# A change to a kernel

A Trainium2 kernel in Tile for eight cores. Each change is traced through the code before it is run; then its result is given, and at the end why.

## The inputs

From the reference program:

~~~python
kernel_name = 'mk_pixart_seq_d1_seqx_r2_67aa4b'
~~~

The reference program's inputs, by name, type and shape, before any split over the cores:

~~~text
x: bfloat16 [16, 1024, 512]
ctx_1024: bfloat16 [16, 64, 512]
cond_1024: bfloat16 [16, 512]
L0_xcond_Wq: bfloat16 [512, 512]
L0_xcond_bq: bfloat16 [512]
L0_xcond_Wkv: bfloat16 [512, 1024]
L0_xcond_bkv: bfloat16 [1024]
L0_xcond_Wp: bfloat16 [512, 512]
L0_xcond_bp: bfloat16 [512]
L0_xcond_Wss_q: bfloat16 [512, 1024]
L0_xcond_bss_q: bfloat16 [1024]
L0_xcond_Wss_kv: bfloat16 [512, 1024]
L0_xcond_bss_kv: bfloat16 [1024]
~~~

## The kernel

This version passes the check below.

~~~python
from concourse import mybir, bass
from concourse.libnrt import PhysicalAddress, fabric_of
from concourse.kernels.custom_comms.mesh import tile_mesh_allgather_device
from concourse.masks import make_identity
BF = mybir.dt.bfloat16
F32 = mybir.dt.float32
ALL = ("core_a", "core_b", "hbm")
ACTF = mybir.ActivationFunctionType
ALU = mybir.AluOpType
ENG = mybir.EngineType
CHUNKS = [[(0, 0, 2)], [(0, 2, 4)], [(0, 6, 2), (1, 0, 2)], [(1, 2, 4)], [(1, 6, 2)]]
NF = [sum(n for _, _, n in ch) for ch in CHUNKS]
NCH = len(CHUNKS)
SAFE = 1e30
def input_shard_spec():
    return {"x": (ALL, None, None), "ctx_1024": (ALL, None, None),
            "L0_xcond_Wss_q": (None, ALL), "L0_xcond_Wss_kv": (None, ALL),
            "L0_xcond_bss_q": (ALL,), "L0_xcond_bss_kv": (ALL,)}
def address(arm, rank):
    lg = arm.logical - arm.logical % 8 + rank
    for pnc in range(8):
        pa = PhysicalAddress(node_id=arm.pa.node_id, rid=arm.pa.rid, pnc=pnc)
        if pa.to_logical() == lg:
            return pa
    raise AssertionError("no such rank")
def engines(src, dst):
    return fabric_of("TRN2").reachable_engines(src.rid, src.pnc // 2, dst.rid, dst.pnc // 2)
GRAINS = [(0, 0, 1), (0, 1, 1)] + [(c, f, 2) for c in range(1, NCH - 1) for f in (0, 2)] + [(NCH - 1, 0, 1), (NCH - 1, 1, 1)]
def place(c, f):
    for b, f0, n in CHUNKS[c]:
        if f < n:
            return b, f0 + f
        f -= n
ORDER = [
    "S1 V0 X T0 T1 T2 T3 A0 Q0 A1 q1 n P0 Q2 P1 q3 x N0 V1",
    "S1 T0 T1 T2 T3 S2 A0 n S3 Q0 A1 A2 q1 A3 q2 Q3 N0 P0 P1 x",
    "S1 T0 T1 T2 T3 S2 A0 p2 n S3 Q0 A1 p3 A2 q1 A3 q2 Q3 N0 P0 P1 x",
    "S1 T0 T1 T2 T3 S2 A0 p2 S3 Q0 A1 p3 A2 q1 A3 q2 Q3 N0 P0 P1",
    "S1 p2 A0 A1 p3 w12 P0 P1",
]
def dview(t, b, f, n):
    return t[b, :, :].rearrange("(p f) d -> p f d", p=128)[:, f:f + n]
def kernel(tc, ins, outs):
    nc = tc.nc
    out = outs[0]
    x, ctx, cond = ins["x"], ins["ctx_1024"], ins["cond_1024"]
    W = {k[9:]: v for k, v in ins.items() if k.startswith("L0_xcond_")}
    SC = 1.0 / (32.0 ** 0.5)
    RG = [list(range(8))]
    with tc.sbuf_pool(name="const", bufs=1) as cp, \
         tc.sbuf_pool(name="work", bufs=2) as wk, \
         tc.sbuf_pool(name="small", bufs=2) as sm, \
         tc.psum_pool(name="ps_mm", bufs=2) as pmm, \
         tc.psum_pool(name="ps_s", bufs=1) as pss, \
         tc.psum_pool(name="ps_o", bufs=2) as pso:
        land = [cp.tile([128, 7, n, 512], BF, name=f"land{i}") for i, (c, f, n) in enumerate(GRAINS)]
        xt = [cp.tile([128, NF[c], 512], BF, name=f"x{c}") for c in range(NCH)]
        wq = cp.tile([128, 4, 512], BF, name="wq")
        wk_ = cp.tile([128, 4, 512], BF, name="wk_")
        wv = cp.tile([128, 4, 512], BF, name="wv")
        wp = cp.tile([128, 4, 512], BF, name="wp")
        kT = cp.tile([128, 4, 2, 64], BF, name="kT")
        vd = [cp.tile([128, 512], BF, name=f"v{b}") for b in range(2)]
        ident = cp.tile([128, 128], BF, name="ident")
        ones = cp.tile([128, 32], BF, name="ones")
        bcol = cp.tile([128, 8], F32, name="bcol")
        bpb = cp.tile([128, 512], BF, name="bpb")
        bvb = cp.tile([128, 512], BF, name="bvb")
        eps = cp.tile([128, 1], F32, name="eps")
        cs = cp.tile([16, 512], BF, name="cs")
        wss = [cp.tile([128, 4, 128], BF, name=f"wss{i}") for i in range(2)]
        bss = cp.tile([128, 2], BF, name="bss")
        brow = cp.tile([8, 128], BF, name="brow")
        cx = cp.tile([128, 512], BF, name="cx")
        mine = cp.tile([128, 2, 16], F32, name="mine")
        every = cp.tile([128, 8, 2, 16], F32, name="every")
        ss = cp.tile([128, 8, 2, 2], F32, name="ss")
        sums = cp.tile([128, NCH, 2, 4], F32, name="sums")
        okay = cp.tile([128, 8], BF, name="okay")
        okays = cp.tile([128, 8, 8], BF, name="okays")
        def load_x(c, lo, n):
            return nc.sync.dma_start(out=xt[c][:, lo:lo + n], in_=dview(x, *place(c, lo), n))
        pid = nc.vector.partition_id()
        table = nc.scalar.preload_act_table_set("natural_log_exp_and_others")
        nc.sync.dma_start(out=cs[:], in_=cond[:, :])
        for i, n in enumerate(("Wss_kv", "Wss_q")):
            nc.sync.dma_start(out=wss[i][:], in_=W[n][:, :].rearrange("(p k) n -> p k n", k=4))
        load_x(0, 0, 2)
        nc.sync.dma_start(out=cx[:], in_=ctx[:, :, :].rearrange("b k d -> (b k) d"))
        with tc.issue_after(table.ins):
            nc.scalar.dma_start(out=bss[:, 0:1], in_=W["bss_kv"][:].rearrange("(p o) -> p o", o=1))
            nc.scalar.dma_start(out=bss[:, 1:2], in_=W["bss_q"][:].rearrange("(p o) -> p o", o=1))
            nc.scalar.dma_start(out=brow[0:4], in_=W["bq"][:].rearrange("(r p) -> r p", p=128))
            nc.scalar.dma_start(out=brow[4:8], in_=W["bkv"][0:512].rearrange("(r p) -> r p", p=128))
        make_identity(nc, ident[:])
        nc.vector.memset(ones[:], 1.0)
        nc.vector.memset(eps[:], 1e-5)
        nc.gpsimd.memset(sums[:], 0.0)
        def rstd(o, v):
            nc.scalar.activation(o, v, ACTF.Ln, bias=eps[:])
            nc.scalar.activation(o, o, ACTF.Exp, scale=-0.5)
        def warm(n):
            t = pso.tile([128, 512], F32, name="warm", tag="oz")
            for i in range(n):
                nc.tensor.matmul(t[:, 0:128], ident[:], ident[:], start=True, stop=True)
        def softmax_is_safe(cc):
            good = sm.tile([128, NCH * 8], F32, name="good", bufs=1)
            count = sm.tile([128, 1], F32, name="count", bufs=1)
            nc.vector.tensor_scalar(good[:], sums[:].rearrange("p c i u -> p (c i u)"), SAFE, 0.0, ALU.is_le, ALU.add, accum_out=count[:])
            nc.vector.tensor_copy(okay[:], count[:].broadcast_to([128, 8]))
            cc.remote_dma_broadcast_einops(okays[:], okay[:], remote_sem=cc.sems[len(GRAINS)], repeat="R p f -> S p R f",
                                           local_sem=cc.sems[len(GRAINS) + 1])
            cc.wait_inc(cc.sems[len(GRAINS)], 16, acquire=[okays[:]])
            cc.wait_inc(cc.sems[len(GRAINS) + 1], nc.gpsimd.remote_dma_broadcast_local_sem_inc, acquire_for_writing=[okay[:]],
                        block_collective=True)
        def all_safe():
            tot = pso.tile([128, 8], F32, name="tot", tag="oz")
            nc.tensor.matmul(tot[0:32], ones[:], okays[:, :, 0], start=True, stop=True)
            one = sm.tile([1, 1], F32, name="one", bufs=1)
            nc.vector.tensor_reduce(one[:], tot[0:1], mybir.AxisListType.X, ALU.add)
            flag = sm.tile([1, 1], mybir.dt.int32, name="flag", bufs=1)
            nc.vector.tensor_copy(flag[:], one[:])
            return nc.values_load(flag[0:1, 0:1])
        def with_true_max():
            half = nc.dram_tensor("redone", [2, 1024, 512], BF)
            full = nc.dram_tensor("redone_all", [16, 1024, 512], BF)
            for c in range(NCH):
                xf = xt[c]
                for f in range(0, NF[c], 2):
                    load_x(c, f, 2)
                n = Norm(c)
                n.stats(*range(NF[c]))
                n.rstd(0, NF[c])
                n.apply(*range(NF[c]))
                xT = wk.tile([128, 4, 512], BF, name="xT", bufs=1)
                qT = wk.tile([128, 4, 512], BF, name="qT")
                onT = wk.tile([128, 4, 512], BF, name="onT")
                transposes(c, n.xn, xT, 0, 1, 2, 3)
                for g in range(4):
                    qproj(c, xT, qT, g)
                for f in range(NF[c]):
                    b = place(c, f)[0]
                    rows = slice(f * 128, f * 128 + 128)
                    o = pso.tile([128, 2, 512], F32, name="o", tag="oz")
                    for jp in range(2):
                        S = pss.tile([128, 2, 512], F32, name="Sq", tag="S")
                        for g in range(4):
                            for ji in range(2):
                                j = 2 * jp + ji
                                nc.tensor.matmul(S[:, ji, g * 64:g * 64 + 64], qT[32 * j:32 * j + 32, g, rows], kT[32 * j:32 * j + 32, g, b],
                                                 start=True, stop=True, tile_position=(32 * j, 0))
                        Sv = S[:, :, 0:256].rearrange("p a (g k) -> p a g k", k=64)
                        m = sm.tile([128, 2, 4], F32, name="m", bufs=1)
                        z = sm.tile([128, 2, 4], F32, name="z", bufs=1)
                        e = sm.tile([128, 2, 4, 64], F32, name="e", bufs=1)
                        p = sm.tile([128, 2, 4, 64], BF, name="p", bufs=1)
                        pT = sm.tile([128, 2, 2, 128], BF, name="pT", bufs=1)
                        nc.vector.tensor_reduce(m[:], Sv, mybir.AxisListType.X, ALU.max)
                        for a in range(2):
                            nc.vector.tensor_tensor(e[:, a], Sv[:, a], m[:, a].unsqueeze(2).broadcast_to([128, 4, 64]), ALU.subtract)
                        nc.scalar.activation(e[:], e[:], ACTF.Exp, scale=SC)
                        nc.vector.tensor_reduce(z[:], e[:], mybir.AxisListType.X, ALU.add)
                        nc.vector.reciprocal(z[:], z[:])
                        for a in range(2):
                            nc.vector.tensor_tensor(p[:, a], e[:, a], z[:, a].unsqueeze(2).broadcast_to([128, 4, 64]), ALU.mult)
                        tp = pmm.tile([128, 2, 2, 128], BF, name="pt", tag="mm")
                        for ji in range(2):
                            for gp in range(2):
                                nc.tensor.transpose(tp[:, ji, gp], p[:, ji, 2 * gp:2 * gp + 2].rearrange("p a k -> p (a k)"), ident[:])
                        nc.vector.tensor_copy(pT[:], tp[:])
                        for ji in range(2):
                            j = 2 * jp + ji
                            for gp in range(2):
                                for gi in range(2):
                                    hd = (2 * gp + gi) * 4 + j
                                    nc.tensor.matmul(o[32 * j:32 * j + 32, gi, gp * 128:gp * 128 + 128],
                                                     vd[b][64 * gi:64 * gi + 64, hd * 32:hd * 32 + 32], pT[64 * gi:64 * gi + 64, ji, gp],
                                                     start=True, stop=True, tile_position=(64 * gi, 32 * j))
                    for gi in range(2):
                        nc.vector.tensor_copy(onT[:].rearrange("p (gp gi) n -> p gi gp n", gi=2)[:, gi, :, rows],
                                              o[:, gi, 0:256].rearrange("p (gp n) -> p gp n", gp=2))
                project(c, onT, *range(NF[c]))
                for f in range(0, NF[c], 2):
                    nc.sync.dma_start(out=dview(half, *place(c, f), 2), in_=xf[:, f:f + 2])
            tile_mesh_allgather_device(tc, full[:, :, :], half[:, :, :], replica_groups=RG)
            nc.sync.dma_start(out=out[:, :, :], in_=full[:, :, :])
        class Norm:
            def __init__(self, c):
                self.c = c
                self.st = sm.tile([128, 4, 6], F32, name="lst")
                self.mv = sm.tile([128, 4, 2], F32, name="lmv")
                self.rs = sm.tile([128, 4], F32, name="lrs")
                self.xn = wk.tile([128, 4, 512], BF, name="xn")
            def stats(self, *fs):
                for f in fs:
                    nc.vector.bn_stats(self.st[:, f], xt[self.c][:, f])
                for f in fs:
                    nc.vector.bn_aggr(self.mv[:, f], self.st[:, f])
            def rstd(self, lo, hi):
                rstd(self.rs[:, lo:hi], self.mv[:, lo:hi, 1])
            def apply(self, *fs):
                for f in fs:
                    nc.vector.tensor_scalar(self.xn[:, f], xt[self.c][:, f], self.mv[:, f, 0:1], self.rs[:, f:f + 1], ALU.subtract, ALU.mult)
                    nc.gpsimd.tensor_tensor(xt[self.c][:, f], xt[self.c][:, f], bpb[:], ALU.add)
        def transposes(c, xn, xT, *ks, act=()):
            for k in ks:
                tp = pmm.tile([128, 512], BF, name="tp", tag="mm")
                for f in range(NF[c]):
                    nc.tensor.transpose(tp[:, f * 128:(f + 1) * 128], xn[:, f, k * 128:(k + 1) * 128], ident[:])
                at = 0
                for b, _, n in CHUNKS[c]:
                    o, i = xT[:, k, at:at + n * 128], tp[:, at:at + n * 128]
                    s, t = ss[:, k, 1, b:b + 1], ss[:, 4 + k, 1, b:b + 1]
                    at += n * 128
                    if k in act:
                        nc.scalar.activation(o, i, ACTF.Identity, bias=t, scale=s)
                    else:
                        nc.vector.tensor_scalar(o, i, s, t, ALU.mult, ALU.add)
        def qproj(c, xT, qT, g, dve=False):
            n = NF[c] * 128
            pq = pmm.tile([128, 512], F32, name="pq", tag="mm")
            for k in range(4):
                nc.tensor.matmul(pq[:, 0:n], wq[:, k, g * 128:(g + 1) * 128], xT[:, k, 0:n], start=(k == 0), stop=(k == 3))
            if dve:
                return nc.vector.tensor_scalar(qT[:, g, 0:n], pq[:, 0:n], bcol[:, g:g + 1], None, ALU.add)
            else:
                return nc.scalar.activation(qT[:, g, 0:n], pq[:, 0:n], ACTF.Identity, bias=bcol[:, g:g + 1])
        def scores(c, qT, E, u):
            w = NF[c] * 64
            ng, jp = 512 // w, u % 2
            S = pss.tile([128, 2, 512], F32, name="S")
            for gi in range(ng):
                g = u // 2 * ng + gi
                for h in range(2):
                    b = place(c, h * NF[c] // 2)[0]
                    for j in (2 * jp, 2 * jp + 1):
                        nc.tensor.matmul(S[64 * h:64 * h + 64, j % 2, gi * w:gi * w + w], kT[32 * j:32 * j + 32, g, b],
                                         qT[32 * j:32 * j + 32, g, w * h:w * h + w],
                                         start=True, stop=True, tile_position=(32 * j, 64 * h))
            E[u] = wk.tile([128, 2, 512], BF, name=f"E{u}", bufs=1)
            nc.scalar.activation(E[u][:].rearrange("p a n -> p (a n)"), S[:].rearrange("p a n -> p (a n)"), ACTF.Exp, scale=SC,
                                 accum_out=sums[:, c, 0, u:u + 1])
        def attend(c, E, onT, a):
            w = NF[c] * 64
            ng, ns = 256 // w, 512 // w
            oz = pso.tile([128, 2, 512], F32, name="oz")
            for z in (1, 0):
                for gi in range(ng):
                    g = a * ng + gi
                    for j in range(4):
                        for h in range(2):
                            b = place(c, h * NF[c] // 2)[0]
                            hd = g * 4 + j
                            lhs = ones[64 * h:64 * h + 64, :] if z else vd[b][64 * h:64 * h + 64, hd * 32:hd * 32 + 32]
                            nc.tensor.matmul(oz[32 * j:32 * j + 32, h, z * 256 + gi * w:z * 256 + gi * w + w], lhs,
                                             E[2 * (g // ns) + j // 2][64 * h:64 * h + 64, j % 2, g % ns * w:g % ns * w + w],
                                             start=True, stop=True, tile_position=(64 * h, 32 * j))
            rz = sm.tile([128, 2, 256], F32, name="rz")
            nc.scalar.activation(rz[:], oz[:, :, 256:512], ACTF.Ln)
            nc.scalar.activation(rz[:], rz[:], ACTF.Exp, scale=-1.0, accum_out=sums[:, c, 1, a:a + 1])
            split = "p h (g n) -> p h g n"
            return nc.vector.tensor_tensor(onT[:, a * ng:a * ng + ng, 0:2 * w].rearrange("p g (h n) -> p h g n", h=2),
                                           oz[:, :, 0:256].rearrange(split, g=ng), rz[:].rearrange(split, g=ng), ALU.mult)
        def project(c, onT, *fs):
            for f in fs:
                po = pmm.tile([128, 512], F32, name="po", tag="mm")
                for g in range(4):
                    nc.tensor.matmul(po[:], onT[:, g, f * 128:(f + 1) * 128], wp[:, g], start=(g == 0), stop=(g == 3))
                nc.vector.tensor_tensor(xt[c][:, f], po[:], xt[c][:, f], ALU.add)
        def send(cc, i):
            c, lo, n = GRAINS[i]
            b, f = place(c, lo)
            for arm in tc.SwitchCoreId([ENG.Pool, ENG.SP], n=128):
                r = arm.logical % 8
                own = xt[c][:, lo:lo + n]
                if r == 0:
                    if i == 0:
                        cc.wait_entry_barrier(synchronizes=[l[:] for l in land])
                    nc.sync.dma_start(out=dview(out, b, f, n), in_=own)
                    cnt = sum(engines(address(arm, s), arm.pa).bit_count() for s in range(1, 8))
                    cc.wait_inc(cc.sems[i], cnt, acquire=[land[i][:]])
                    for s in range(1, 8):
                        nc.sync.dma_start(out=dview(out, 2 * s + b, f, n), in_=land[i][:, s - 1])
                else:
                    pa = address(arm, 0)
                    cc.remote_dma(land[i][:, r - 1], own, remote_sem=cc.sems[i], pid=pa.pnc, routing_id=pa.rid,
                                  dma_engine_mask=engines(arm.pa, pa))
        with tc.manual_schedule(engines={ENG.PE, ENG.Activation, ENG.DVE}):
            n0 = Norm(0)
            with tc.collective(replica_groups=RG, shared_outs=[every[:]], sems=2) as cc:
                recv, sent = cc.sems
                tcn = pmm.tile([128, 4, 16], BF, name="tcn", tag="mm")
                for k in range(4):
                    nc.tensor.transpose(tcn[:, k], cs[:].rearrange("b (p k) -> b k p", k=4)[:, k], ident[0:16, 0:16])
                sg = sm.tile([128, 4, 16], F32, name="sg", bufs=1)
                sil = sm.tile([128, 4, 16], BF, name="sil", bufs=1)
                nc.scalar.activation(sg[:], tcn[:], ACTF.Exp, scale=-1.0)
                nc.scalar.activation(sg[:], sg[:], ACTF.Ln, bias=1.0)
                nc.scalar.activation(sg[:], sg[:], ACTF.Exp, scale=-1.0)
                nc.vector.tensor_tensor(sil[:], tcn[:], sg[:], ALU.mult)
                pst = pmm.tile([128, 2, 16], F32, name="pst", tag="mm")
                for i in range(2):
                    for k in range(4):
                        nc.tensor.matmul(pst[:, i], wss[i][:, k], sil[:, k], start=(k == 0), stop=(k == 3))
                done = nc.vector.tensor_tensor(mine[:], pst[:], bss[:].unsqueeze(2).broadcast_to([128, 2, 16]), ALU.add)
                cc.remote_dma_broadcast_einops(every[:].rearrange("p r i b -> p r (i b)"), mine[:].rearrange("p i b -> p (i b)"),
                                               remote_sem=recv, repeat="R p f -> S p R f", local_sem=sent)
                cc.wait_inc(recv, 16, acquire=[every[:]])
                cc.wait_inc(sent, nc.gpsimd.remote_dma_broadcast_local_sem_inc, acquire_for_writing=[mine[:]], block_collective=True)
                first = nc.sync.dma_start(out=wq[:], in_=W["Wq"][:, :].rearrange("(k p) n -> p k n", p=128))
                tc.add_manual_dep(first.ins, done.ins.name, mybir.DependencyInfo(mybir.DependencyClass.Sync, mybir.DependencyReason.DATA),
                                  reason="loads behind the exchange")
                with tc.issue_after(first.ins):
                    nc.sync.dma_start(out=wk_[:], in_=W["Wkv"][:, 0:512].rearrange("(k p) n -> p k n", p=128))
                    nc.sync.dma_start(out=wv[:], in_=W["Wkv"][:, 512:1024].rearrange("(k p) n -> p k n", p=128))
                    load_x(1, 0, 2)
                    load_x(1, 2, 2)
                    nc.sync.dma_start(out=bvb[:], in_=W["bkv"][512:1024].partition_broadcast(128))
                    nc.sync.dma_start(out=wp[:], in_=W["Wp"][:, :].rearrange("(k p) n -> p k n", p=128))
                    nc.sync.dma_start(out=bpb[:], in_=W["bp"][:].partition_broadcast(128))
                    for c in range(2, NCH):
                        for f in range(0, NF[c], 2):
                            load_x(c, f, 2)
            st = sm.tile([128, 6], F32, name="st", bufs=1)
            mv = sm.tile([128, 2], F32, name="mv", bufs=1)
            rs = sm.tile([128, 1], F32, name="rs", bufs=1)
            nm = sm.tile([128, 1], F32, name="nm", bufs=1)
            cn = sm.tile([128, 512], BF, name="cn", bufs=1)
            n0.stats(0, 1)
            n0.rstd(0, 2)
            warm(25)
            nc.vector.bn_stats(st[:], cx[:])
            nc.vector.bn_aggr(mv[:], st[:])
            rstd(rs[:], mv[:, 1:2])
            nc.vector.tensor_copy(ss[:], every[:, :, :, bass.ds(pid * 2, 2)])
            nc.vector.tensor_scalar(ss[:, 0:4], ss[:, 0:4], 1.0, None, ALU.add)
            skv, tkv = sm.tile([128, 8], F32, name="skv", bufs=1), sm.tile([128, 8], F32, name="tkv", bufs=1)
            nc.vector.tensor_copy(skv[:].rearrange("p (k b) -> p k b", b=2), ss[:, 0:4, 0])
            nc.vector.tensor_copy(tkv[:].rearrange("p (k b) -> p k b", b=2), ss[:, 4:8, 0])
            nc.vector.scalar_tensor_tensor(nm[:], mv[:, 0:1], -1.0, rs[:], ALU.mult, ALU.mult)
            nc.scalar.activation(cn[:], cx[:], ACTF.Identity, bias=nm[:], scale=rs[:])
            tcx = pss.tile([128, 4, 2, 64], BF, name="tcx", tag="S")
            for k in range(4):
                nc.tensor.transpose(tcx[:, k].rearrange("p b n -> p (b n)"), cn[:, k * 128:(k + 1) * 128], ident[:])
            n0.apply(0, 1)
            tb = pmm.tile([128, 8], BF, name="tb", tag="mm")
            nc.tensor.transpose(tb[:], brow[:], ident[0:8, 0:8])
            warm(12)
            xkf = sm.tile([128, 8, 64], F32, name="xkf", bufs=1)
            xkT = sm.tile([128, 4, 2, 64], BF, name="xkT", bufs=1)
            flat = "p k b n -> p (k b) n"
            nc.vector.tensor_copy(bcol[:], tb[:])
            nc.vector.tensor_tensor(xkf[:], tcx[:].rearrange(flat), skv[:].unsqueeze(2).broadcast_to([128, 8, 64]), ALU.mult)
            xT = wk.tile([128, 4, 512], BF, name="xT", bufs=1)
            transposes(0, n0.xn, xT, 0, 1, act=(0, 2))
            nc.vector.tensor_tensor(xkT[:].rearrange(flat), xkf[:], tkv[:].unsqueeze(2).broadcast_to([128, 8, 64]), ALU.add)
            transposes(0, n0.xn, xT, 2, 3, act=(0, 2))
            pk = pso.tile([128, 4, 2, 64], F32, name="pk", tag="oz")
            for g in range(4):
                for k in range(4):
                    nc.tensor.matmul(pk[:, g], wk_[:, k, g * 128:(g + 1) * 128], xkT[:, k], start=(k == 0), stop=(k == 3))
            qT = wk.tile([128, 4, 512], BF, name="qT")
            nc.vector.tensor_tensor(kT[:].rearrange("p g b n -> p g (b n)"), pk[:].rearrange("p g b n -> p g (b n)"),
                                    bcol[:, 4:8].unsqueeze(2).broadcast_to([128, 4, 128]), ALU.add)
            for g in range(3):
                qproj(0, xT, qT, g, dve=g == 1)
            last = qproj(0, xT, qT, 3, dve=True)
            E = {}
        with tc.manual_schedule(engines={ENG.PE}):
            scores(0, qT, E, 0)
            def values(b):
                pv = pso.tile([128, 512], F32, name="pv", tag="oz")
                for k in range(4):
                    for t in range(2):
                        nc.tensor.matmul(pv[64 * t:64 * t + 64], xkT[:, k, b], wv[:, k], start=(k == 0), stop=(k == 3),
                                         tile_position=(0, 64 * t))
                nc.vector.tensor_tensor(vd[b][:], pv[:], bvb[:], ALU.add)
            n = Norm(1)
            with tc.issue_after(last.ins):
                n.stats(0, 1, 2, 3)
            n.rstd(0, 4)
            norms = {1: n}
            with tc.collective(replica_groups=RG, shared_outs=[l[:] for l in land] + [okays[:]], sems=len(GRAINS) + 2) as cc:
                left = {i: n for i, (c, lo, n) in enumerate(GRAINS)}
                prev = None
                def proj(c, onT, f):
                    project(c, onT, f)
                    for i, (gc, lo, n) in enumerate(GRAINS):
                        if gc == c and lo <= f < lo + n:
                            left[i] -= 1
                            if not left[i]:
                                send(cc, i)
                for c in range(NCH):
                    onT = wk.tile([128, 4, 512], BF, name="onT")
                    if c + 1 < NCH:
                        nx = norms[c + 1]
                        xT = wk.tile([128, 4, 512], BF, name="xT", bufs=1)
                        qN = wk.tile([128, 4, 512], BF, name="qT")
                    for op in ORDER[c].split():
                        op, i = op[0], int(op[1:] or 0)
                        if op == "S":
                            scores(c, qT, E, i)
                        elif op == "A":
                            m = attend(c, E, onT, i)
                            if c == NCH - 1 and i == 1:
                                softmax_is_safe(cc)
                        elif op == "P":
                            proj(c, onT, i)
                        elif op == "p":
                            proj(c - 1, prev, i)
                        elif op == "T":
                            transposes(c + 1, nx.xn, xT, i)
                        elif op in "Qq":
                            qproj(c + 1, xT, qN, i, dve=op == "q")
                        elif op == "N":
                            scores(c + 1, qN, E, i)
                        elif op == "V":
                            values(i)
                        elif op == "X":
                            nx.apply(*range(NF[c + 1]))
                        elif op == "n":
                            norms[c + 2] = n = Norm(c + 2)
                            with tc.issue_after(m.ins):
                                n.stats(*range(NF[c + 2]))
                            n.rstd(0, NF[c + 2])
                        elif op == "x":
                            n.apply(*range(NF[c + 2]))
                        elif op == "w":
                            warm(i)
                    prev, qT = onT, qN
        safe = all_safe()
        with tc.If(safe != 8 * 128 * NCH * 8):
            with_true_max()
~~~

## The check

Each version is built for the chip and then run in the instruction-level simulator with its race detector on. The run must end, and the outputs must be finite and agree with the reference within bounds. A version can fail by a data race, a semaphore race, a deadlock, NaN or inf, wrong values, a read of memory that it has not written, or a refusal by the build. The simulator fills memory that was never written with NaN and refuses most reads of bytes that still belong to an earlier tile. Tile gives a tile its slot at its first write; tiles of one tag take their slots in the order in which the code first writes them, while other ready work may be reordered; a deadlock over slots is found when the kernel is built.

## Change 1, to the kernel above

~~~diff
--- before.py
+++ after.py
@@ -32,7 +32,7 @@
             return b, f0 + f
         f -= n
 ORDER = [
-    "S1 V0 X T0 T1 T2 T3 A0 Q0 A1 q1 n P0 Q2 P1 q3 x N0 V1",
+    "S1 V0 A0 A1 X T0 T1 T2 T3 Q0 P0 P1 n q1 Q2 q3 N0 V1 x",
     "S1 T0 T1 T2 T3 S2 A0 n S3 Q0 A1 A2 q1 A3 q2 Q3 N0 P0 P1 x",
     "S1 T0 T1 T2 T3 S2 A0 p2 n S3 Q0 A1 p3 A2 q1 A3 q2 Q3 N0 P0 P1 x",
     "S1 T0 T1 T2 T3 S2 A0 p2 S3 Q0 A1 p3 A2 q1 A3 q2 Q3 N0 P0 P1",
@@ -87,6 +87,7 @@
             nc.sync.dma_start(out=wss[i][:], in_=W[n][:, :].rearrange("(p k) n -> p k n", k=4))
         load_x(0, 0, 2)
         nc.sync.dma_start(out=cx[:], in_=ctx[:, :, :].rearrange("b k d -> (b k) d"))
+        nc.sync.dma_start(out=wq[:], in_=W["Wq"][:, :].rearrange("(k p) n -> p k n", p=128))
         with tc.issue_after(table.ins):
             nc.scalar.dma_start(out=bss[:, 0:1], in_=W["bss_kv"][:].rearrange("(p o) -> p o", o=1))
             nc.scalar.dma_start(out=bss[:, 1:2], in_=W["bss_q"][:].rearrange("(p o) -> p o", o=1))
@@ -198,10 +199,13 @@
                     nc.vector.bn_aggr(self.mv[:, f], self.st[:, f])
             def rstd(self, lo, hi):
                 rstd(self.rs[:, lo:hi], self.mv[:, lo:hi, 1])
-            def apply(self, *fs):
+            def apply(self, *fs, bias=True):
                 for f in fs:
                     nc.vector.tensor_scalar(self.xn[:, f], xt[self.c][:, f], self.mv[:, f, 0:1], self.rs[:, f:f + 1], ALU.subtract, ALU.mult)
-                    nc.gpsimd.tensor_tensor(xt[self.c][:, f], xt[self.c][:, f], bpb[:], ALU.add)
+                    if bias:
+                        self.bias(f)
+            def bias(self, f):
+                nc.gpsimd.tensor_tensor(xt[self.c][:, f], xt[self.c][:, f], bpb[:], ALU.add)
         def transposes(c, xn, xT, *ks, act=()):
             for k in ks:
                 tp = pmm.tile([128, 512], BF, name="tp", tag="mm")
@@ -303,15 +307,39 @@
                     for k in range(4):
                         nc.tensor.matmul(pst[:, i], wss[i][:, k], sil[:, k], start=(k == 0), stop=(k == 3))
                 done = nc.vector.tensor_tensor(mine[:], pst[:], bss[:].unsqueeze(2).broadcast_to([128, 2, 16]), ALU.add)
+                st = sm.tile([128, 6], F32, name="st", bufs=1)
+                mv = sm.tile([128, 2], F32, name="mv", bufs=1)
+                rs = sm.tile([128, 1], F32, name="rs", bufs=1)
+                nm = sm.tile([128, 1], F32, name="nm", bufs=1)
+                cn = sm.tile([128, 512], BF, name="cn", bufs=1)
+                tb = pso.tile([128, 8], BF, name="tb", tag="oz")
+                nc.tensor.transpose(tb[:], brow[:], ident[0:8, 0:8])
+                warm(28)
+                n0.stats(0, 1)
+                n0.rstd(0, 2)
+                nc.vector.bn_stats(st[:], cx[:])
+                nc.vector.bn_aggr(mv[:], st[:])
+                rstd(rs[:], mv[:, 1:2])
+                n0.apply(0, 1, bias=False)
+                nc.vector.scalar_tensor_tensor(nm[:], mv[:, 0:1], -1.0, rs[:], ALU.mult, ALU.mult)
+                nc.vector.tensor_copy(bcol[:], tb[:])
+                nc.scalar.activation(cn[:], cx[:], ACTF.Identity, bias=nm[:], scale=rs[:])
+                tps = [pmm.tile([128, 2, 256], BF, name=f"tp{i}", tag="mm") for i in range(2)]
+                for k in range(4):
+                    for f in range(2):
+                        nc.tensor.transpose(tps[k // 2][:, k % 2, f * 128:(f + 1) * 128], n0.xn[:, f, k * 128:(k + 1) * 128], ident[:])
+                tcx = pss.tile([128, 4, 2, 64], BF, name="tcx", tag="S")
+                for k in range(4):
+                    nc.tensor.transpose(tcx[:, k].rearrange("p b n -> p (b n)"), cn[:, k * 128:(k + 1) * 128], ident[:])
                 cc.remote_dma_broadcast_einops(every[:].rearrange("p r i b -> p r (i b)"), mine[:].rearrange("p i b -> p (i b)"),
                                                remote_sem=recv, repeat="R p f -> S p R f", local_sem=sent)
                 cc.wait_inc(recv, 16, acquire=[every[:]])
                 cc.wait_inc(sent, nc.gpsimd.remote_dma_broadcast_local_sem_inc, acquire_for_writing=[mine[:]], block_collective=True)
-                first = nc.sync.dma_start(out=wq[:], in_=W["Wq"][:, :].rearrange("(k p) n -> p k n", p=128))
-                tc.add_manual_dep(first.ins, done.ins.name, mybir.DependencyInfo(mybir.DependencyClass.Sync, mybir.DependencyReason.DATA),
+                arrived = nc.vector.tensor_copy(ss[:], every[:, :, :, bass.ds(pid * 2, 2)])
+                first = nc.sync.dma_start(out=wk_[:], in_=W["Wkv"][:, 0:512].rearrange("(k p) n -> p k n", p=128))
+                tc.add_manual_dep(first.ins, arrived.ins.name, mybir.DependencyInfo(mybir.DependencyClass.Sync, mybir.DependencyReason.DATA),
                                   reason="loads behind the exchange")
                 with tc.issue_after(first.ins):
-                    nc.sync.dma_start(out=wk_[:], in_=W["Wkv"][:, 0:512].rearrange("(k p) n -> p k n", p=128))
                     nc.sync.dma_start(out=wv[:], in_=W["Wkv"][:, 512:1024].rearrange("(k p) n -> p k n", p=128))
                     load_x(1, 0, 2)
                     load_x(1, 2, 2)
@@ -321,50 +349,31 @@
                     for c in range(2, NCH):
                         for f in range(0, NF[c], 2):
                             load_x(c, f, 2)
-            st = sm.tile([128, 6], F32, name="st", bufs=1)
-            mv = sm.tile([128, 2], F32, name="mv", bufs=1)
-            rs = sm.tile([128, 1], F32, name="rs", bufs=1)
-            nm = sm.tile([128, 1], F32, name="nm", bufs=1)
-            cn = sm.tile([128, 512], BF, name="cn", bufs=1)
-            n0.stats(0, 1)
-            n0.rstd(0, 2)
-            warm(25)
-            nc.vector.bn_stats(st[:], cx[:])
-            nc.vector.bn_aggr(mv[:], st[:])
-            rstd(rs[:], mv[:, 1:2])
-            nc.vector.tensor_copy(ss[:], every[:, :, :, bass.ds(pid * 2, 2)])
             nc.vector.tensor_scalar(ss[:, 0:4], ss[:, 0:4], 1.0, None, ALU.add)
-            skv, tkv = sm.tile([128, 8], F32, name="skv", bufs=1), sm.tile([128, 8], F32, name="tkv", bufs=1)
-            nc.vector.tensor_copy(skv[:].rearrange("p (k b) -> p k b", b=2), ss[:, 0:4, 0])
-            nc.vector.tensor_copy(tkv[:].rearrange("p (k b) -> p k b", b=2), ss[:, 4:8, 0])
-            nc.vector.scalar_tensor_tensor(nm[:], mv[:, 0:1], -1.0, rs[:], ALU.mult, ALU.mult)
-            nc.scalar.activation(cn[:], cx[:], ACTF.Identity, bias=nm[:], scale=rs[:])
-            tcx = pss.tile([128, 4, 2, 64], BF, name="tcx", tag="S")
+            xT = wk.tile([128, 4, 512], BF, name="xT", bufs=1)
             for k in range(4):
-                nc.tensor.transpose(tcx[:, k].rearrange("p b n -> p (b n)"), cn[:, k * 128:(k + 1) * 128], ident[:])
-            n0.apply(0, 1)
-            tb = pmm.tile([128, 8], BF, name="tb", tag="mm")
-            nc.tensor.transpose(tb[:], brow[:], ident[0:8, 0:8])
-            warm(12)
-            xkf = sm.tile([128, 8, 64], F32, name="xkf", bufs=1)
+                s, t = ss[:, k, 1, 0:1], ss[:, 4 + k, 1, 0:1]
+                if k % 2:
+                    nc.vector.tensor_scalar(xT[:, k, 0:256], tps[k // 2][:, k % 2], s, t, ALU.mult, ALU.add)
+                else:
+                    nc.scalar.activation(xT[:, k, 0:256], tps[k // 2][:, k % 2], ACTF.Identity, bias=t, scale=s)
             xkT = sm.tile([128, 4, 2, 64], BF, name="xkT", bufs=1)
-            flat = "p k b n -> p (k b) n"
-            nc.vector.tensor_copy(bcol[:], tb[:])
-            nc.vector.tensor_tensor(xkf[:], tcx[:].rearrange(flat), skv[:].unsqueeze(2).broadcast_to([128, 8, 64]), ALU.mult)
-            xT = wk.tile([128, 4, 512], BF, name="xT", bufs=1)
-            transposes(0, n0.xn, xT, 0, 1, act=(0, 2))
-            nc.vector.tensor_tensor(xkT[:].rearrange(flat), xkf[:], tkv[:].unsqueeze(2).broadcast_to([128, 8, 64]), ALU.add)
-            transposes(0, n0.xn, xT, 2, 3, act=(0, 2))
+            for k in range(4):
+                for b in range(2):
+                    nc.vector.tensor_scalar(xkT[:, k, b], tcx[:, k, b], ss[:, k, 0, b:b + 1], ss[:, 4 + k, 0, b:b + 1], ALU.mult, ALU.add)
+            qT = wk.tile([128, 4, 512], BF, name="qT")
+            qproj(0, xT, qT, 0)
+            qproj(0, xT, qT, 1, dve=True)
             pk = pso.tile([128, 4, 2, 64], F32, name="pk", tag="oz")
             for g in range(4):
                 for k in range(4):
                     nc.tensor.matmul(pk[:, g], wk_[:, k, g * 128:(g + 1) * 128], xkT[:, k], start=(k == 0), stop=(k == 3))
-            qT = wk.tile([128, 4, 512], BF, name="qT")
             nc.vector.tensor_tensor(kT[:].rearrange("p g b n -> p g (b n)"), pk[:].rearrange("p g b n -> p g (b n)"),
                                     bcol[:, 4:8].unsqueeze(2).broadcast_to([128, 4, 128]), ALU.add)
-            for g in range(3):
-                qproj(0, xT, qT, g, dve=g == 1)
+            qproj(0, xT, qT, 2)
             last = qproj(0, xT, qT, 3, dve=True)
+            n0.bias(0)
+            n0.bias(1)
             E = {}
         with tc.manual_schedule(engines={ENG.PE}):
             scores(0, qT, E, 0)
~~~

### Trace

1. Hunks in order.
 - `ORDER[0]`: `A0 A1` come before `X`; `P0 P1` come before `n`; `N0 V1` come before `x`.
 - `wq` load moves up beside `cx`, before the first collective.
 - `Norm.apply` gains `bias=True`, and the GpSimd add of `bpb` becomes `Norm.bias`.
 - The first collective now holds `tb` (tag `oz`), `warm(28)`, the chunk 0 and context norms, `tps` (two `mm` tiles), `tcx` (tag `S`), and `arrived`, the copy into `ss`. `first` is now the `wk_` load and depends on `arrived`.
 - After it: `skv`, `tkv`, `xkf` are gone. `xT` is written from `tps`, `xkT` from `tcx`. `qproj` 0 and 1 precede `pk`, and `n0.bias` runs last.

2. `ORDER[0]` names. `A1` sets `m` before `n` uses it. `X` uses `nx = norms[1]`. `x` uses `n`, by then `Norm(2)`; the `n` in `for i, (gc, lo, n)` is local to `proj`. `P0` reads `onT[:, g]` for g=0..3: with w=128, ng=2, `A0` writes g 0 and 1 and `A1` writes g 2 and 3, both earlier. `V0` writes `vd[0]` before `A0` reads it, and chunk 0 lies wholly in b=0. `V1` still precedes chunk 2, the first user of b=1. Every name has its writer.

3. Could E0 be overwritten early by `N0`? For c=0, g//4 is 0, so `A0` and `A1` read E[0] and E[1]. Both are written in the code before `N0`, which takes the single E0 slot after them. The release follows those reads.

4. PSUM slots in `oz` (two). First writes: `tb`, `warm`, `pk`, pv of `V0`, oz of `A0`, oz of `A1`, pv of `V1`. `tb` is released by `nc.vector.tensor_copy(bcol[:], tb[:])`, which comes before `arrived` on the ordered DVE. `warm` ends with its own matmuls. pv is released by the `vd` add, which needs `bvb`, a load behind `first`. `first` needs only `arrived`. No later `oz` tile is needed by an earlier one's reader.

5. `mm` (two slots). `tcn` and `pst` are first; `tps[0]` takes the slot freed by `sil`, `tps[1]` the one freed by `done`. Both stay live over the exchange. Does anything else want `mm` meanwhile? `tb` is now in `oz`, and the next `mm` tile is pq of `qproj(0, xT, qT, 0)`, after all four `xT` writes. The PE has nothing between that would wait for an `mm` slot. Each `tps` tile is 2*256*2 = 1024 bytes, within one bank. The `S` slot goes to `tcx`, whose eight `xkT` reads precede `scores(0, qT, E, 0)`.

6. Can the exchange wait on itself? `mine` comes from `done`, before all moved work. The moved DVE, ACT and PE work needs `cx`, `xt[0]`, `brow`, `ident` and `eps`, all loaded or set before the collective. `arrived` waits for `cc.wait_inc(recv, 16, acquire=[every[:]])`; the SP loads behind `first` wait for `arrived`. Nothing ahead of `arrived` reads `wk_`, `wv`, `bpb` or chunk 1. `wq` no longer waits on `done`, and nobody else touches its bytes. The chain has no loop.

7. Does reading `every` inside the collective race with the peers' writes? The copy follows, in code, the wait that acquires `every`, as `send` copies `land` out inside its own collective after a like acquire. How the acquire lowers is not printed; the printed wait does name these bytes. The semaphores and counts (recv 16, sent) are unchanged.

8. Bank sharing: for k=0 ACT reads `tps[0]`, for k=1 DVE reads the same 2 KiB bank. The Trainium skill, on PSUM, says that even two reads by ScalarE and VectorE in one bank and quadrant collide. Nothing in the loop orders them by data. Tile, though, serializes any same-bank pair from two engines within one tensor, and both accesses are to the one tile `tps[0]`. The order is k0 ACT, k1 DVE; then k2, k3 on `tps[1]`. The collision is ruled out by that dependency. The old `transposes` used a separate tile per k, so this pair is new.

9. Transposes packed in one bank: four per `tps` tile and four in `tcx`, each with 128 bf16 columns on a 4-byte boundary. Per the Trainium skill's PSUM page, a 2-byte transpose places each element right when runs are even and aligned, and none accumulates, so cleared written-bits do no harm.

10. Values. `arrived` copies `ss`, then the +1 on `ss[:, 0:4]` precedes `xT` and `xkT` on DVE, and ACT's k=0 read depends on it. The chunk 0 scale is `ss[:, k, 1, 0:1]`, b=0, what `transposes` took. For `xkT`, scale `ss[:, k, 0, b]` and shift `ss[:, 4 + k, 0, b]` equal the removed `skv` and `tkv` at (k b). The intermediate was F32 before, and the DVE computes in FP32 now. Operands are legal: one PSUM tensor input, two [128,1] F32 scalars, bf16 into SBUF.

11. `bcol` is copied before `qproj` reads it. `cn` needs `nm`, now written by DVE just ahead. `qT` and `kT` are complete before the first scores.

12. The split bias: could `P0` add to `xt[0]` before `bpb` is in it, or could the norm see biased x? `n0.stats` and the `n0.apply` reads precede `n0.bias(0)` in code, a WAR that Tile tracks. `project` comes later and writes the same slices, so it waits. `bpb` is loaded in the code before `n0.bias`. GpSimd operands are all SBUF. `with_true_max` uses the default `bias=True` and a reloaded x, so its result is as before.

13. Pool and sends. `x` on Pool follows both sends of chunk 0, as it did before. Core 0's `wait_inc` on `sems[0]` needs only the peers' `P0`, and no peer waits on core 0's later work except for readiness of `land`, untouched here.

14. Norm slots (two): `Norm(2)` at `n` takes n0's `lst`, `lmv`, `lrs`, whose last readers, in `n0.stats` and `n0.apply`, ran before the exchange. `xn` of `Norm(2)` at `x` takes n0's, last read by the `tps` transposes. `Norm(3)` follows `X` and chunk 0's T0 to T3. No slot is asked for too soon.

15. Weighing: no fault was followed to a failure. The riskiest accesses are the ACT and DVE reads of one `tps` bank, closed by Tile's same-tensor bank ordering, and the `arrived` copy inside the collective, closed by `acquire=[every[:]]`. What remains open is only how the unprinted collective code treats a consumer inside its scope. The forecast is a pass.

Verdict before the run: it passes the check (chance of passing: 83 in 100).

### Result

The version passed the check.

## Why change 1 passed

A near version read memory that it had not written, or went out of bounds:

~~~text
concourse.bass_interp.WorkerFailure: Worker process crashed during simulation: 1 (exit code 1), 2 (exit code 1), 3 (exit code 1), 5 (exit code 1), 6 (exit code 1), 7 (exit code 1), 8 (exit code 1)
Worker 1 raised RuntimeError: Attempt to read data for sbuf tensor bpb_137 (id: 31) accessed memory that's uninitialized
(The other workers' errors are in this exception's `raised`, and on stderr.)
~~~

From that version to this one:

~~~diff
--- before.py
+++ after.py
@@ -200,8 +200,11 @@
             def rstd(self, lo, hi):
                 rstd(self.rs[:, lo:hi], self.mv[:, lo:hi, 1])
-            def apply(self, *fs):
+            def apply(self, *fs, bias=True):
                 for f in fs:
                     nc.vector.tensor_scalar(self.xn[:, f], xt[self.c][:, f], self.mv[:, f, 0:1], self.rs[:, f:f + 1], ALU.subtract, ALU.mult)
-                    nc.gpsimd.tensor_tensor(xt[self.c][:, f], xt[self.c][:, f], bpb[:], ALU.add)
+                    if bias:
+                        self.bias(f)
+            def bias(self, f):
+                nc.gpsimd.tensor_tensor(xt[self.c][:, f], xt[self.c][:, f], bpb[:], ALU.add)
         def transposes(c, xn, xT, *ks, act=()):
             for k in ks:
@@ -318,5 +321,5 @@
                 nc.vector.bn_aggr(mv[:], st[:])
                 rstd(rs[:], mv[:, 1:2])
-                n0.apply(0, 1)
+                n0.apply(0, 1, bias=False)
                 nc.vector.scalar_tensor_tensor(nm[:], mv[:, 0:1], -1.0, rs[:], ALU.mult, ALU.mult)
                 nc.vector.tensor_copy(bcol[:], tb[:])
@@ -370,4 +373,6 @@
             qproj(0, xT, qT, 2)
             last = qproj(0, xT, qT, 3, dve=True)
+            n0.bias(0)
+            n0.bias(1)
             E = {}
         with tc.manual_schedule(engines={ENG.PE}):
~~~

The place most likely to break is the moved chunk 0 norm. `n0.apply(0, 1, bias=False)` now stands inside the first collective, ahead of the line that loads `bpb`: `nc.sync.dma_start(out=bpb[:], in_=W["bp"][:].partition_broadcast(128))`. Dependencies follow the order in which the code writes accesses, so a reader placed before the writer gets no wait on it.

The near version called `n0.apply(0, 1)` there. Its GpSimd add read `bpb[:]` with no earlier write, and the simulator stopped with `bpb_137` "accessed memory that's uninitialized". The passing version takes that add out of `apply`, by `if bias:`, and issues `n0.bias(0)` and `n0.bias(1)` after `last`, below the load. The add then waits for the load, and for the norm's reads of `xt[0]`; `project` on chunk 0 comes later still.

The other risk is `arrived`, which reads `every` inside the collective. `cc.wait_inc(recv, 16, acquire=[every[:]])` stands above it. That call holds no engine by itself, but this core's later reads of `every` wait for the 16. The two-engine reads of one `tps` tile are serialized by Tile within a tensor.

The trace in hindsight. The forecast was right. Step 12 decided it: it asks about the split bias and closes on "`bpb` is loaded in the code before `n0.bias`"; the near version's message confirms this. Step 7 also holds; the doubt it left, how the acquire lowers, is settled: later reads of the named bytes wait for the count.

Step 13 is false in "no peer waits on core 0's later work except for readiness of `land`": in `softmax_is_safe` each core's later reads of `okays` wait for 16, and 2 of those come from core 0's broadcast. The change leaves that exchange as it was, so the conclusion stands. Step 14 goes too far in "ran before the exchange": the broadcast needs only `mine`, so `n0.apply` is ordered ahead of `arrived`, not ahead of the exchange. Its slot conclusions stand, since `Norm(2)` comes later in the code. Step 8 rests on Tile's same-tensor bank ordering, which the pass agrees with in the simulator; not run on a chip.

To carry over. When a helper that does two jobs is moved up past a block of loads, check each operand of each job against the line that first writes it, and leave behind the part whose operand is loaded later.
